# DLRM interaction tower: embedding lookups, pairwise dot products, three-layer MLP

A Trainium2 kernel in raw Bass, and a series of changes to it. Each change is traced through the code, then its result is given.

The asserts, `early`, `MOST_SMALL`, `cuts` and the 512-wide banks fix the sizes: four tiles of 128 samples and 27 features, namely the dense one, 17 large tables fetched by indirect DMA and 9 small tables looked up with one-hot matmuls. The tensor engine fills a ring of four banks in `bank_ps` in the order of the list `fills`, and the scalar engine empties them in that order, into `T` for the features; `bank_ready` and `bank_taken` count fills and takes. For each tile `gram` forms all dot products in `gram_ps`, and the vector engine transposes them into `z` and copies the diagonals into `pairs`. The pairs are transposed and multiplied through three layers, with the first hidden layer in `h1_ps` and the other two in the ring. Every order between engines, and between dependent vector instructions, comes from an explicit semaphore wait.

## The inputs

The reference program's inputs, by name, type and shape:

~~~text
r_dense: float32 [512, 128]
ids: int32 [512, 26]
tbl_0: float32 [1000, 128]
tbl_1: float32 [1000, 128]
tbl_2: float32 [125000, 128]
tbl_3: float32 [12500, 128]
tbl_4: float32 [1250, 128]
tbl_5: float32 [12500, 128]
tbl_6: float32 [12500, 128]
tbl_7: float32 [12500, 128]
tbl_8: float32 [1250, 128]
tbl_9: float32 [1250, 128]
tbl_10: float32 [1250, 128]
tbl_11: float32 [12500, 128]
tbl_12: float32 [1000, 128]
tbl_13: float32 [1250, 128]
tbl_14: float32 [1250, 128]
tbl_15: float32 [1250, 128]
tbl_16: float32 [1000, 128]
tbl_17: float32 [1000, 128]
tbl_18: float32 [1000, 128]
tbl_19: float32 [1000, 128]
tbl_20: float32 [1250, 128]
tbl_21: float32 [1250, 128]
tbl_22: float32 [1000, 128]
tbl_23: float32 [1000, 128]
tbl_24: float32 [12500, 128]
tbl_25: float32 [1250, 128]
W_top1: float32 [479, 512]
b_top1: float32 [512]
W_top2: float32 [512, 256]
b_top2: float32 [256]
W_top3: float32 [256, 1]
~~~

## The kernel

This version passes the check below.

~~~python
from contextlib import ExitStack
import numpy as np
import concourse.bass as bass
from concourse import mybir
F32 = mybir.dt.float32
F32R = mybir.dt.float32r
BF16 = mybir.dt.bfloat16
I32 = mybir.dt.int32
ALU = mybir.AluOpType
ACT = mybir.ActivationFunctionType
P = 128
SMALL_ROWS = 1024
MOST_SMALL = 9
ROWS_PER_PARTITION = 8
RING = 4
RAW = 3
AHEAD = 1
WARM_UP = 12
def slots_of(table_rows):
    small = [n for n, v in enumerate(table_rows) if v <= SMALL_ROWS and v % ROWS_PER_PARTITION == 0][:MOST_SMALL]
    large = [n for n in range(len(table_rows)) if n not in small]
    return large, small, [0] + [n + 1 for n in large] + [n + 1 for n in small]
def pair_rows(features):
    F = len(features)
    rows = []
    for i in range(F):
        for k in range(1, F // 2 + 1):
            a, b = sorted((features[i], features[(i + k) % F]))
            rows.append(a * F - a * (a + 1) // 2 + b - a - 1)
    return rows
def dlrm_tower(nc, dense, ids_pt, ids_small, tables, W1, b1, W2, b2, W3, out):
    B, D = dense.shape
    NT = B // P
    F = len(tables) + 1
    H1, H2 = W1.shape[1], W2.shape[1]
    N1, N2 = H1 // P, H2 // P
    K = F // 2
    PAIRS = F * K
    large, small, _ = slots_of([t.shape[0] for t in tables])
    NL, NS = len(large), len(small)
    RPP = ROWS_PER_PARTITION
    ZC = 3
    Z_PARTS = 3
    ZK = PAIRS // ZC
    PER = F // ZC
    assert F % 2 == 1 and F <= 32 and D == P and F % ZC == 0 and ZK <= P and PER + K <= F
    assert N1 == 4 and N2 == 2
    groups = [range(s, min(s + 4, NL + 1)) for s in range(0, NL + 1, 4)]
    NG = len(groups)
    early = 8
    cuts = [(12, 12, 12), (13, 14, 15), (16, 17, 20), (20, 20, 20)]
    def groups_around(t):
        behind, later, last = cuts[t]
        assert last >= min(NT, t + 2) * NG and early >= NG
        return range(cuts[t - 1][2] if t else early, behind), range(behind, later), range(later, last)
    fills = []
    for j in range(NS):
        fills += [("table", j)] + [("group", j - 1)] * (1 <= j <= early)
    for t in range(NT):
        behind, later, last = groups_around(t)
        fills += [("group", n) for n in behind]
        if t == NT - 1:
            fills += [("y", t - 1)]
        fills += [("pairs", t, c) for c in range(ZC)]
        fills += [("group", n) for n in later]
        if 1 <= t < NT - 1:
            fills += [("h2", t - 1, n) for n in range(N2)]
        if t == NT - 2:
            fills += [("group", n) for n in last[:-1]] + [("y", t - 1)]
            fills += [("h2", t, n) for n in range(AHEAD)] + [("group", last[-1])]
            fills += [("h2", t, n) for n in range(AHEAD, N2)]
        else:
            fills += [("group", n) for n in last]
            if t >= 1 and t < NT - 2:
                fills += [("y", t - 1)]
    fills += [("h2", NT - 1, n) for n in range(N2)] + [("y", NT - 1)]
    fill_of = {what: r for r, what in enumerate(fills)}
    with ExitStack() as ctx:
        def sb(name, shape, dt=F32):
            return ctx.enter_context(nc.sbuf_tensor(name, shape, dt))
        def sem(name):
            return ctx.enter_context(nc.semaphore(name))
        bank_ps = ctx.enter_context(nc.psum_tensor("bank_ps", [P, RING, 512], F32))
        gram_ps = ctx.enter_context(nc.psum_tensor("gram_ps", [P, 32, 32], F32))
        h1_ps = ctx.enter_context(nc.psum_tensor("h1_ps", [P, 2, 512], F32))
        index = sb("index", [P, NT, F - 1], I32)
        rows = sb("rows", [P, NT, NL, D])
        dense_sb = sb("dense_sb", [P, NT, D])
        T = sb("T", [P, B, F])
        ident = sb("ident", [P, P])
        row_id_i = sb("row_id_i", [P, RPP], I32)
        row_id = sb("row_id", [P, RPP])
        minus_row_id = sb("minus_row_id", [P, 1])
        one = sb("one", [P, 1])
        scratch = sb("scratch", [P, 1])
        warm = sb("warm", [P, 512], BF16)
        distance = sb("distance", [P, B])
        ids_bc = sb("ids_bc", [P, NS, B], I32)
        raw = sb("raw", [P, RAW, RPP * D])
        hi = sb("hi", [P, 2, RPP * D], F32R)
        lo = sb("lo", [P, 2, RPP * D], F32R)
        onehot = sb("onehot", [P, 2, RPP, B], F32R)
        z = sb("z", [P, F + K, 32])
        pairs = sb("pairs", [P, PAIRS])
        zt = sb("zt", [P, ZC, P])
        h1 = sb("h1", [P, N1, P])
        h2 = sb("h2", [P, N2, P])
        y = sb("y", [1, B])
        w1z = sb("w1z", [P, ZC, H1])
        w1d = sb("w1d", [P, H1])
        w2 = sb("w2", [P, N1, H2])
        w3 = sb("w3", [P, N2])
        bias1 = sb("bias1", [P, N1])
        bias2 = sb("bias2", [P, N2])
        index_in = sem("index_in")
        dense_in = sem("dense_in")
        weights_in = sem("weights_in")
        ids_in = [sem(f"ids_in{j}") for j in range(NS)]
        raw_in = [sem(f"raw_in{i}") for i in range(RAW)]
        rows_in = [sem(f"rows_in{n}") for n in range(NT * NG)]
        ident_zeroed = sem("ident_zeroed")
        ident_ready = sem("ident_ready")
        row_id_made = sem("row_id_made")
        row_id_ready = sem("row_id_ready")
        one_ready = sem("one_ready")
        warm_ready = sem("warm_ready")
        distance_ready = sem("distance_ready")
        gram_cleared = sem("gram_cleared")
        hi_ready = sem("hi_ready")
        lo_ready = sem("lo_ready")
        onehot_ready = sem("onehot_ready")
        last_onehot_ready = sem("last_onehot_ready")
        bank_ready = sem("bank_ready")
        bank_taken = sem("bank_taken")
        gram_ready = sem("gram_ready")
        z_ready = sem("z_ready")
        z_repeated = sem("z_repeated")
        pairs_ready = sem("pairs_ready")
        h1_done = sem("h1_done")
        h1_relu = sem("h1_relu")
        out_stored = sem("out_stored")
        block = ctx.enter_context(nc.Block())
        def table_rows(j):
            return tables[small[j]].shape[0] // RPP
        @block.sync
        def _(sp):
            sp.dma_start(index[:], ids_pt).then_inc(index_in, 16)
            def load_ids(j):
                sp.dma_start(ids_bc[:, j, :], ids_small[j:j + 1, :].broadcast_to([P, B])).then_inc(ids_in[j], 16)
            def load_table(j):
                if j >= RAW:
                    sp.wait_ge(lo_ready, j - RAW + 1)
                n = table_rows(j)
                src = tables[small[j]].rearrange("(p c) d -> p (c d)", c=RPP)
                cut = n // 16 * 16
                sp.dma_start(raw[0:cut, j % RAW, :], src[0:cut, :]).then_inc(raw_in[j % RAW], 16)
                sp.dma_start(raw[cut:n, j % RAW, :], src[cut:n, :]).then_inc(raw_in[j % RAW], 16)
            load_ids(0)
            load_table(0)
            load_ids(1)
            load_table(1)
            sp.dma_start(dense_sb[:], dense.rearrange("(t p) d -> p t d", p=P)).then_inc(dense_in, 16)
            for j in range(2, NS):
                load_ids(j)
                load_table(j)
            sp.dma_start(w1d[:], W1[PAIRS:PAIRS + D, :]).then_inc(weights_in, 16)
            sp.dma_start(w1z[0:ZK, :, :], W1[0:PAIRS, :].rearrange("(c p) n -> p c n", c=ZC)
                         ).then_inc(weights_in, 16)
            sp.dma_start(w2[:], W2.rearrange("(c p) n -> p c n", p=P)).then_inc(weights_in, 16)
            sp.dma_start(w3[:], W3).then_inc(weights_in, 16)
            sp.dma_start(bias1[:], b1).then_inc(weights_in, 16)
            sp.dma_start(bias2[:], b2).then_inc(weights_in, 16)
            sp.wait_ge(bank_taken, fill_of["y", NT - 1] + 1)
            sp.dma_start(out.rearrange("b o -> o b"), y[:]).then_inc(out_stored, 16)
            sp.wait_ge(out_stored, 16)
        WEIGHTS = 6 * 16
        @block.gpsimd
        def _(pool):
            nc.gpsimd.memset(ident[:], 0.0).then_inc(ident_zeroed, 1)
            pool.wait_ge(ident_zeroed, 1)
            nc.gpsimd.affine_select(out=ident[:], in_=ident[:], compare_op=ALU.not_equal, fill=1.0, base=0,
                                    pattern=[[-1, P]], channel_multiplier=1).then_inc(ident_ready, 1)
            nc.gpsimd.iota(row_id_i[:], pattern=[[1, RPP]], base=0, channel_multiplier=RPP
                           ).then_inc(row_id_made, 1)
            pool.wait_ge(index_in, 16)
            for t in range(NT):
                for g, slots in enumerate(groups):
                    for s in slots:
                        if s == 0:
                            continue
                        n = large[s - 1]
                        nc.gpsimd.indirect_dma_start(
                            out=rows[:, t, s - 1, :], out_offset=None, in_=tables[n],
                            in_offset=bass.IndirectOffsetOnAxis(ap=index[:, t, n:n + 1], axis=0),
                        ).then_inc(rows_in[t * NG + g], 16)
        def slot_columns(t, slots):
            return T[:, t * P:(t + 1) * P, slots[0]:slots[0] + len(slots)].rearrange("d b s -> d s b")
        @block.scalar
        def _(act):
            def high_part(j):
                act.wait_ge(raw_in[j % RAW], 32 * (j // RAW + 1))
                if j >= 2:
                    act.wait_ge(bank_ready, fill_of["table", j - 2] + 1)
                n = table_rows(j)
                nc.scalar.activation(hi[0:n, j % 2, :], raw[0:n, j % RAW, :], ACT.Copy).then_inc(hi_ready, 1)
            def take_table(j):
                r = fill_of["table", j]
                act.wait_ge(bank_ready, r + 1)
                nc.scalar.activation(T[:, :, NL + 1 + j], bank_ps[:, r % RING, :], ACT.Copy
                                     ).then_inc(bank_taken, 1)
            def take_group(n):
                r = fill_of["group", n]
                t, slots = n // NG, groups[n % NG]
                act.wait_ge(bank_ready, r + 1)
                nc.scalar.activation(
                    slot_columns(t, slots),
                    bank_ps[:, r % RING, 0:len(slots) * P].rearrange("d (s b) -> d s b", b=P),
                    ACT.Copy).then_inc(bank_taken, 1)
            def repeat_columns(t):
                act.wait_ge(z_ready, Z_PARTS * t + 1)
                nc.scalar.activation(z[:, F:F + K, :], z[:, 0:K, :], ACT.Copy).then_inc(z_repeated, 1)
            def take_pairs(t, c):
                r = fill_of["pairs", t, c]
                act.wait_ge(bank_ready, r + 1)
                if t >= 1:
                    act.wait_ge(h1_done, 2 * t)
                nc.scalar.activation(zt[0:ZK, c, :], bank_ps[0:ZK, r % RING, 0:P], ACT.Copy).then_inc(bank_taken, 1)
            def relu_h2(t, n):
                r = fill_of["h2", t, n]
                act.wait_ge(bank_ready, r + 1)
                if t >= 1:
                    act.wait_ge(bank_ready, fill_of["y", t - 1] + 1)
                nc.scalar.activation(h2[:, n, :], bank_ps[:, r % RING, 0:P], ACT.Relu, bias=bias2[:, n:n + 1]
                                     ).then_inc(bank_taken, 1)
            def take_y(t):
                r = fill_of["y", t]
                act.wait_ge(bank_ready, r + 1)
                nc.scalar.activation(y[:, t * P:(t + 1) * P], bank_ps[0:1, r % RING, 0:P], ACT.Copy
                                     ).then_inc(bank_taken, 1)
            def last_onehot(j):
                n = table_rows(j)
                c = RPP - 1
                act.wait_ge(ids_in[j], 16)
                if j >= 1:
                    act.wait_ge(last_onehot_ready, j)
                nc.scalar.activation(distance[0:n, :], ids_bc[0:n, j, :], ACT.Abs, bias=minus_row_id[0:n, :]
                                     ).then_inc(distance_ready, 1)
                act.wait_ge(distance_ready, j + 1)
                if j >= 2:
                    act.wait_ge(bank_ready, fill_of["table", j - 2] + 1)
                nc.scalar.activation(onehot[0:n, j % 2, c, :], distance[0:n, :], ACT.Relu, bias=one[0:n, :],
                                     scale=-1.0).then_inc(last_onehot_ready, 1)
            act.wait_ge(one_ready, 1)
            nc.scalar.activation(scratch[:], one[:], ACT.Copy)
            act.wait_ge(row_id_ready, 2)
            for j in range(2):
                high_part(j)
                last_onehot(j)
            for j in range(NS):
                take_table(j)
                if j + 2 < NS:
                    high_part(j + 2)
                if 1 <= j <= early:
                    take_group(j - 1)
                if j + 2 < NS:
                    last_onehot(j + 2)
            act.wait_ge(weights_in, WEIGHTS)
            for t in range(NT):
                behind, later, last = groups_around(t)
                for n in behind[:2]:
                    take_group(n)
                repeat_columns(t)
                for n in behind[2:]:
                    take_group(n)
                if t == NT - 1:
                    take_y(t - 1)
                for c in range(ZC):
                    take_pairs(t, c)
                for n in later:
                    take_group(n)
                if 1 <= t < NT - 1:
                    for n in range(N2):
                        relu_h2(t - 1, n)
                for n in last[:-1] if t == NT - 2 else last:
                    take_group(n)
                if 1 <= t < NT - 1:
                    take_y(t - 1)
                if t == NT - 2:
                    for n in range(AHEAD):
                        relu_h2(t, n)
                    take_group(last[-1])
                    for n in range(AHEAD, N2):
                        relu_h2(t, n)
            for n in range(N2):
                relu_h2(NT - 1, n)
            take_y(NT - 1)
        @block.vector
        def _(dve):
            nc.vector.memset(warm[:], 0.0).then_inc(warm_ready, 1)
            nc.vector.memset(one[:], 1.0).then_inc(one_ready, 1)
            nc.vector.memset(gram_ps[:], 0.0).then_inc(gram_cleared, 1)
            dve.wait_ge(row_id_made, 1)
            nc.vector.tensor_copy(row_id[:], row_id_i[:]).then_inc(row_id_ready, 1)
            nc.vector.tensor_scalar(minus_row_id[:], row_id_i[:, RPP - 1:RPP], -1.0, None, ALU.mult
                                    ).then_inc(row_id_ready, 1)
            dve.wait_ge(row_id_ready, 2)
            for j in range(NS):
                n = table_rows(j)
                dve.wait_ge(ids_in[j], 16)
                if j >= 2:
                    dve.wait_ge(bank_ready, fill_of["table", j - 2] + 1)
                for c in range(RPP - 1):
                    nc.vector.tensor_scalar(onehot[0:n, j % 2, c, :], ids_bc[0:n, j, :],
                                            row_id[0:n, c:c + 1], None, ALU.is_equal).then_inc(onehot_ready, 1)
                dve.wait_ge(hi_ready, j + 1)
                nc.vector.tensor_tensor(lo[0:n, j % 2, :], raw[0:n, j % RAW, :], hi[0:n, j % 2, :].bitcast(F32),
                                        ALU.subtract).then_inc(lo_ready, 1)
            dve.wait_ge(weights_in, WEIGHTS)
            def regroup(t):
                dve.wait_ge(gram_ready, t + 1)
                if t >= 1:
                    dve.wait_ge(pairs_ready, ZC * t)
                g = gram_ps[:].rearrange("p g j -> p j g")
                if t >= 1:
                    dve.wait_ge(z_repeated, t)
                nc.vector.transpose(z[:, 0:K, :], g[:, 0:K, :]).then_inc(z_ready, 1)
                nc.vector.transpose(z[:, K:PER + K, :], g[:, K:PER + K, :]).then_inc(z_ready, 1)
                nc.vector.transpose(z[:, PER + K:F, :], g[:, PER + K:F, :]).then_inc(z_ready, 1)
                if t >= 1:
                    dve.wait_ge(bank_ready, fill_of["pairs", t - 1, ZC - 1] + 1)
                for c in range(ZC):
                    if c <= 1:
                        dve.wait_ge(z_ready, Z_PARTS * t + 2 + c)
                    if c == 1:
                        dve.wait_ge(z_repeated, t + 1)
                    whole = z[:, :, :]
                    diagonals = bass.AP(whole.tensor, whole.offset + 32 + 33 * PER * c,
                                        [list(whole.ap[0]), [33, PER], [32, K]])
                    nc.vector.tensor_copy(pairs[:, c * ZK:(c + 1) * ZK].rearrange("b (i k) -> b i k", k=K),
                                          diagonals).then_inc(pairs_ready, 1)
            def relu_h1(t):
                for h in range(2):
                    dve.wait_ge(h1_done, 2 * t + h + 1)
                    if t >= 1:
                        dve.wait_ge(bank_ready, fill_of["h2", t - 1, N2 - 1] + 1)
                    for n in range(2 * h, 2 * h + 2):
                        nc.vector.tensor_scalar(h1[:, n, :], h1_ps[:, h, (n % 2) * P:(n % 2 + 1) * P],
                                                bias1[:, n:n + 1], 0.0, ALU.add, ALU.max).then_inc(h1_relu, 1)
            for t in range(NT):
                regroup(t)
                if 1 <= t < NT - 1:
                    relu_h1(t - 1)
                if t >= NT - 2:
                    relu_h1(t)
        @block.tensor
        def _(pe):
            def one_hot(j):
                r = fill_of["table", j]
                if r >= RING:
                    pe.wait_ge(bank_taken, r - RING + 1)
                n = table_rows(j)
                pe.wait_ge(hi_ready, j + 1)
                for c in range(RPP):
                    if c < RPP - 1:
                        pe.wait_ge(onehot_ready, (RPP - 1) * j + c + 1)
                    else:
                        pe.wait_ge(last_onehot_ready, j + 1)
                    nc.tensor.matmul(bank_ps[:, r % RING, :], hi[0:n, j % 2, c * D:(c + 1) * D],
                                     onehot[0:n, j % 2, c, :], start=(c == 0), stop=False)
                pe.wait_ge(lo_ready, j + 1)
                for c in range(RPP):
                    last = nc.tensor.matmul(bank_ps[:, r % RING, :], lo[0:n, j % 2, c * D:(c + 1) * D],
                                            onehot[0:n, j % 2, c, :], start=False, stop=(c == RPP - 1))
                last.then_inc(bank_ready, 1)
            def turn_group(n):
                r = fill_of["group", n]
                t, slots = n // NG, groups[n % NG]
                if n == 0:
                    pe.wait_ge(ident_ready, 1)
                    pe.wait_ge(dense_in, 16)
                pe.wait_ge(rows_in[n], 16 * sum(s > 0 for s in slots))
                if r >= RING:
                    pe.wait_ge(bank_taken, r - RING + 1)
                for i, s in enumerate(slots):
                    src = dense_sb[:, t, :] if s == 0 else rows[:, t, s - 1, :]
                    last = nc.tensor.transpose(bank_ps[:, r % RING, i * P:(i + 1) * P], src, ident[:])
                last.then_inc(bank_ready, 1)
            def gram(t):
                pe.wait_ge(bank_taken, max(fill_of["group", (t + 1) * NG - 1], fill_of["table", NS - 1]) + 1)
                if t == 0:
                    pe.wait_ge(gram_cleared, 1)
                else:
                    pe.wait_ge(z_ready, Z_PARTS * t)
                for g in range(32):
                    for q in range(4):
                        v = T[:, t * P + 32 * q + g, :]
                        last = nc.tensor.matmul(gram_ps[32 * q:32 * q + F, g, 0:F], v, v, start=True, stop=True)
                last.then_inc(gram_ready, 1)
            def turn_pairs(t, c):
                r = fill_of["pairs", t, c]
                pe.wait_ge(bank_taken, r - RING + 1)
                if t == 0:
                    for _ in range(1 if c == 0 else 1 if c == 1 else 0):
                        nc.tensor.matmul(bank_ps[:, r % RING, :], warm[:, 0:P], warm[:], start=True, stop=True)
                pe.wait_ge(pairs_ready, ZC * t + c + 1)
                nc.tensor.transpose(bank_ps[0:ZK, r % RING, 0:P], pairs[:, c * ZK:(c + 1) * ZK], ident[:]
                                    ).then_inc(bank_ready, 1)
            def h1_sums(n):
                return h1_ps[:, n // 2, (n % 2) * P:(n % 2 + 1) * P]
            def layer1_dense(t):
                pe.wait_ge(weights_in, WEIGHTS)
                for n in range(N1):
                    if t >= 1 and n % 2 == 0:
                        pe.wait_ge(h1_relu, N1 * (t - 1) + n + 2)
                    nc.tensor.matmul(h1_sums(n), w1d[:, n * P:(n + 1) * P], T[:, t * P:(t + 1) * P, 0],
                                     start=(n % 2 == 0), stop=False, skip_group_check=True)
            def layer1_pairs(t):
                for c in range(ZC):
                    pe.wait_ge(bank_taken, fill_of["pairs", t, c] + 1)
                    for n in range(N1):
                        last = nc.tensor.matmul(h1_sums(n), w1z[0:ZK, c, n * P:(n + 1) * P], zt[0:ZK, c, :],
                                                start=False, stop=(c == ZC - 1), skip_group_check=True)
                        if c == ZC - 1 and n % 2 == 1:
                            last.then_inc(h1_done, 1)
            def layer2(t, halves):
                for n in halves:
                    r = fill_of["h2", t, n]
                    pe.wait_ge(bank_taken, r - RING + 1)
                    for c in range(N1):
                        if n == 0:
                            pe.wait_ge(h1_relu, N1 * t + c + 1)
                        last = nc.tensor.matmul(bank_ps[:, r % RING, 0:P], w2[:, c, n * P:(n + 1) * P], h1[:, c, :],
                                                start=(c == 0), stop=(c == N1 - 1))
                    last.then_inc(bank_ready, 1)
            def layer3(t):
                r = fill_of["y", t]
                for c in range(N2):
                    pe.wait_ge(bank_taken, max(fill_of["h2", t, c], r - RING) + 1)
                    last = nc.tensor.matmul(bank_ps[0:1, r % RING, 0:P], w3[:, c:c + 1], h2[:, c, :],
                                            start=(c == 0), stop=(c == N2 - 1))
                last.then_inc(bank_ready, 1)
            pe.wait_ge(warm_ready, 1)
            for _ in range(WARM_UP):
                nc.tensor.matmul(bank_ps[:, 0, :], warm[:, 0:P], warm[:], start=True, stop=True)
            for j in range(NS):
                one_hot(j)
                if 1 <= j <= early:
                    turn_group(j - 1)
            layer1_dense(0)
            for t in range(NT):
                behind, later, last = groups_around(t)
                gram(t)
                for n in behind:
                    turn_group(n)
                if 1 <= t < NT - 1:
                    if t >= 2:
                        layer1_dense(t - 1)
                    layer1_pairs(t - 1)
                if t == NT - 1:
                    layer3(t - 1)
                    layer1_dense(t)
                for c in range(ZC):
                    turn_pairs(t, c)
                for n in later:
                    turn_group(n)
                if 1 <= t < NT - 1:
                    layer2(t - 1, range(N2))
                if t == NT - 2:
                    layer1_dense(t)
                    layer1_pairs(t)
                for n in last[:-1] if t == NT - 2 else last:
                    turn_group(n)
                if 1 <= t < NT - 1:
                    layer3(t - 1)
                if t == NT - 2:
                    layer2(t, range(AHEAD))
                    turn_group(last[-1])
                    layer2(t, range(AHEAD, N2))
            layer1_pairs(NT - 1)
            layer2(NT - 1, range(N2))
            layer3(NT - 1)
def kernel(**inputs):
    import concourse.bacc as bacc
    from concourse.bass_utils import run_bass_kernel_spmd
    ids = np.asarray(inputs["ids"])
    B, N = ids.shape
    tables = [np.ascontiguousarray(inputs[f"tbl_{n}"]) for n in range(N)]
    _, small, features = slots_of([t.shape[0] for t in tables])
    pairs = (N + 1) * N // 2
    W1 = np.asarray(inputs["W_top1"])
    arrays = {
        "dense": np.ascontiguousarray(inputs["r_dense"]),
        "ids_pt": np.ascontiguousarray(ids.reshape(B // P, P, N).transpose(1, 0, 2)),
        "ids_small": np.ascontiguousarray(ids[:, small].T),
        "W1": np.concatenate([W1[pair_rows(features)], W1[pairs:]], axis=0),
        "b1": np.ascontiguousarray(np.asarray(inputs["b_top1"]).reshape(-1, P).T),
        "W2": np.ascontiguousarray(inputs["W_top2"]),
        "b2": np.ascontiguousarray(np.asarray(inputs["b_top2"]).reshape(-1, P).T),
        "W3": np.ascontiguousarray(np.asarray(inputs["W_top3"]).reshape(-1, P).T),
    }
    arrays |= {f"tbl_{n}": t for n, t in enumerate(tables)}
    nc = bacc.Bacc("TRN2", target_bir_lowering=False, num_devices=1)
    args = {name: nc.dram_tensor(name, a.shape, mybir.dt.from_np(a.dtype), kind="ExternalInput").ap()
            for name, a in arrays.items()}
    out = nc.dram_tensor("y_out", (B, 1), F32, kind="ExternalOutput").ap()
    dlrm_tower(nc, args["dense"], args["ids_pt"], args["ids_small"], [args[f"tbl_{n}"] for n in range(N)],
               args["W1"], args["b1"], args["W2"], args["b2"], args["W3"], out)
    r = run_bass_kernel_spmd(nc, [arrays], core_ids=[0])
    return r.results[0]["y_out"]
~~~

## The check

Each version is built for the chip and then run in the instruction-level simulator with its race detector on. The run must end, and the outputs must be finite and agree with the reference within bounds. A version can fail by a data race (a PSUM bank conflict among them), a semaphore race, a deadlock, NaN or inf, wrong values, a read of memory that it has not written, or a refusal by the build. The simulator fills memory that was never written with NaN and refuses most reads of bytes that still belong to an earlier tile.

## Change 1, to the kernel above

~~~diff
--- before.py
+++ after.py
@@ -40,7 +40,6 @@
     NL, NS = len(large), len(small)
     RPP = ROWS_PER_PARTITION
     ZC = 3
-    Z_PARTS = 3
     ZK = PAIRS // ZC
     PER = F // ZC
     assert F % 2 == 1 and F <= 32 and D == P and F % ZC == 0 and ZK <= P and PER + K <= F
@@ -55,7 +54,7 @@
         return range(cuts[t - 1][2] if t else early, behind), range(behind, later), range(later, last)
     fills = []
     for j in range(NS):
-        fills += [("table", j)] + [("group", j - 1)] * (1 <= j <= early)
+        fills += [("table", j)] + [("group", j)] * (j < early)
     for t in range(NT):
         behind, later, last = groups_around(t)
         fills += [("group", n) for n in behind]
@@ -113,6 +112,7 @@
         bias1 = sb("bias1", [P, N1])
         bias2 = sb("bias2", [P, N2])
         index_in = sem("index_in")
+        first_dense_in = sem("first_dense_in")
         dense_in = sem("dense_in")
         weights_in = sem("weights_in")
         ids_in = [sem(f"ids_in{j}") for j in range(NS)]
@@ -157,9 +157,11 @@
                 sp.dma_start(raw[cut:n, j % RAW, :], src[cut:n, :]).then_inc(raw_in[j % RAW], 16)
             load_ids(0)
             load_table(0)
+            sp.dma_start(dense_sb[:, 0, :], dense[0:P, :]).then_inc(dense_in, 16)
             load_ids(1)
             load_table(1)
-            sp.dma_start(dense_sb[:], dense.rearrange("(t p) d -> p t d", p=P)).then_inc(dense_in, 16)
+            sp.dma_start(dense_sb[:, 1:NT, :], dense[P:B, :].rearrange("(t p) d -> p t d", p=P)
+                         ).then_inc(dense_in, 16)
             for j in range(2, NS):
                 load_ids(j)
                 load_table(j)
@@ -217,7 +219,7 @@
                     bank_ps[:, r % RING, 0:len(slots) * P].rearrange("d (s b) -> d s b", b=P),
                     ACT.Copy).then_inc(bank_taken, 1)
             def repeat_columns(t):
-                act.wait_ge(z_ready, Z_PARTS * t + 1)
+                act.wait_ge(z_ready, 2 * t + 1)
                 nc.scalar.activation(z[:, F:F + K, :], z[:, 0:K, :], ACT.Copy).then_inc(z_repeated, 1)
             def take_pairs(t, c):
                 r = fill_of["pairs", t, c]
@@ -260,8 +262,8 @@
                 take_table(j)
                 if j + 2 < NS:
                     high_part(j + 2)
-                if 1 <= j <= early:
-                    take_group(j - 1)
+                if j < early:
+                    take_group(j)
                 if j + 2 < NS:
                     last_onehot(j + 2)
             act.wait_ge(weights_in, WEIGHTS)
@@ -324,13 +326,12 @@
                 if t >= 1:
                     dve.wait_ge(z_repeated, t)
                 nc.vector.transpose(z[:, 0:K, :], g[:, 0:K, :]).then_inc(z_ready, 1)
-                nc.vector.transpose(z[:, K:PER + K, :], g[:, K:PER + K, :]).then_inc(z_ready, 1)
-                nc.vector.transpose(z[:, PER + K:F, :], g[:, PER + K:F, :]).then_inc(z_ready, 1)
+                nc.vector.transpose(z[:, K:F, :], g[:, K:F, :]).then_inc(z_ready, 1)
                 if t >= 1:
                     dve.wait_ge(bank_ready, fill_of["pairs", t - 1, ZC - 1] + 1)
                 for c in range(ZC):
-                    if c <= 1:
-                        dve.wait_ge(z_ready, Z_PARTS * t + 2 + c)
+                    if c == 0:
+                        dve.wait_ge(z_ready, 2 * t + 2)
                     if c == 1:
                         dve.wait_ge(z_repeated, t + 1)
                     whole = z[:, :, :]
@@ -377,7 +378,8 @@
                 t, slots = n // NG, groups[n % NG]
                 if n == 0:
                     pe.wait_ge(ident_ready, 1)
-                    pe.wait_ge(dense_in, 16)
+                if 0 in slots:
+                    pe.wait_ge(dense_in, 32 if t else 16)
                 pe.wait_ge(rows_in[n], 16 * sum(s > 0 for s in slots))
                 if r >= RING:
                     pe.wait_ge(bank_taken, r - RING + 1)
@@ -390,7 +392,7 @@
                 if t == 0:
                     pe.wait_ge(gram_cleared, 1)
                 else:
-                    pe.wait_ge(z_ready, Z_PARTS * t)
+                    pe.wait_ge(z_ready, 2 * t)
                 for g in range(32):
                     for q in range(4):
                         v = T[:, t * P + 32 * q + g, :]
@@ -398,11 +400,8 @@
                 last.then_inc(gram_ready, 1)
             def turn_pairs(t, c):
                 r = fill_of["pairs", t, c]
+                pe.wait_ge(pairs_ready, ZC * t + c + 1)
                 pe.wait_ge(bank_taken, r - RING + 1)
-                if t == 0:
-                    for _ in range(1 if c == 0 else 1 if c == 1 else 0):
-                        nc.tensor.matmul(bank_ps[:, r % RING, :], warm[:, 0:P], warm[:], start=True, stop=True)
-                pe.wait_ge(pairs_ready, ZC * t + c + 1)
                 nc.tensor.transpose(bank_ps[0:ZK, r % RING, 0:P], pairs[:, c * ZK:(c + 1) * ZK], ident[:]
                                     ).then_inc(bank_ready, 1)
             def h1_sums(n):
@@ -444,8 +443,8 @@
                 nc.tensor.matmul(bank_ps[:, 0, :], warm[:, 0:P], warm[:], start=True, stop=True)
             for j in range(NS):
                 one_hot(j)
-                if 1 <= j <= early:
-                    turn_group(j - 1)
+                if j < early:
+                    turn_group(j)
             layer1_dense(0)
             for t in range(NT):
                 behind, later, last = groups_around(t)
~~~

The change splits the load of `dense_sb` into two copies that both count on `dense_in`, merges two transposes in `regroup`, drops the warm matmuls in `turn_pairs`, and puts group j right after table j. Two things are to be checked: whether `dense_in` at 16 means that `dense_sb[:, 0, :]` has landed, and whether `fills` and the scalar and tensor programs list tables and groups in the same order.

The copy into `dense_sb[:, 0, :]` and the copy into `dense_sb[:, 1:NT, :]` each add 16 to `dense_in`. Between them SP issues `load_ids(1)` and `load_table(1)`, and `sp.wait_ge(lo_ready, j - RAW + 1)` applies only from j = 3, so both copies can be in flight together. The Trainium skill, page "DMA: Bandwidth & Descriptors", says that a copy's 16 is counted by engines that finish independently. Both copies span 128 partitions and use 16 engines. Eight engines that are through with both copies bring the count to 16 while the other eight have landed nothing. `pe.wait_ge(dense_in, 32 if t else 16)` then passes for group 0, and its transpose reads parts of `dense_sb[:, 0, :]` that have not arrived.

`fills` now runs table 0, group 0, up to table 7, group 7, then table 8. The scalar loop runs `take_table(j)` and `take_group(j)` for j below 8, and the tensor loop `one_hot(j)` and `turn_group(j)`. These orders agree, so the wait on the shared `dense_in` is what breaks.

Verdict: it fails with a semaphore race.

Result: the version failed with a semaphore race.

~~~text
SemaphoreRace: PE (I-742) waits for semaphore $102 dense_in >= 16, which can be met by SP (I-56) (incremented it to 16) and also by SP (I-60) (incremented it to 32): on hardware the wait may pass after either.
~~~

## Change 2, to the kernel above

~~~diff
--- before.py
+++ after.py
@@ -40,7 +40,6 @@
     NL, NS = len(large), len(small)
     RPP = ROWS_PER_PARTITION
     ZC = 3
-    Z_PARTS = 3
     ZK = PAIRS // ZC
     PER = F // ZC
     assert F % 2 == 1 and F <= 32 and D == P and F % ZC == 0 and ZK <= P and PER + K <= F
@@ -55,7 +54,7 @@
         return range(cuts[t - 1][2] if t else early, behind), range(behind, later), range(later, last)
     fills = []
     for j in range(NS):
-        fills += [("table", j)] + [("group", j - 1)] * (1 <= j <= early)
+        fills += [("table", j)] + [("group", j)] * (j < early)
     for t in range(NT):
         behind, later, last = groups_around(t)
         fills += [("group", n) for n in behind]
@@ -113,6 +112,7 @@
         bias1 = sb("bias1", [P, N1])
         bias2 = sb("bias2", [P, N2])
         index_in = sem("index_in")
+        first_dense_in = sem("first_dense_in")
         dense_in = sem("dense_in")
         weights_in = sem("weights_in")
         ids_in = [sem(f"ids_in{j}") for j in range(NS)]
@@ -157,9 +157,11 @@
                 sp.dma_start(raw[cut:n, j % RAW, :], src[cut:n, :]).then_inc(raw_in[j % RAW], 16)
             load_ids(0)
             load_table(0)
+            sp.dma_start(dense_sb[:, 0, :], dense[0:P, :]).then_inc(first_dense_in, 16)
             load_ids(1)
             load_table(1)
-            sp.dma_start(dense_sb[:], dense.rearrange("(t p) d -> p t d", p=P)).then_inc(dense_in, 16)
+            sp.dma_start(dense_sb[:, 1:NT, :], dense[P:B, :].rearrange("(t p) d -> p t d", p=P)
+                         ).then_inc(dense_in, 16)
             for j in range(2, NS):
                 load_ids(j)
                 load_table(j)
@@ -217,7 +219,7 @@
                     bank_ps[:, r % RING, 0:len(slots) * P].rearrange("d (s b) -> d s b", b=P),
                     ACT.Copy).then_inc(bank_taken, 1)
             def repeat_columns(t):
-                act.wait_ge(z_ready, Z_PARTS * t + 1)
+                act.wait_ge(z_ready, 2 * t + 1)
                 nc.scalar.activation(z[:, F:F + K, :], z[:, 0:K, :], ACT.Copy).then_inc(z_repeated, 1)
             def take_pairs(t, c):
                 r = fill_of["pairs", t, c]
@@ -260,8 +262,8 @@
                 take_table(j)
                 if j + 2 < NS:
                     high_part(j + 2)
-                if 1 <= j <= early:
-                    take_group(j - 1)
+                if j < early:
+                    take_group(j)
                 if j + 2 < NS:
                     last_onehot(j + 2)
             act.wait_ge(weights_in, WEIGHTS)
@@ -324,15 +326,14 @@
                 if t >= 1:
                     dve.wait_ge(z_repeated, t)
                 nc.vector.transpose(z[:, 0:K, :], g[:, 0:K, :]).then_inc(z_ready, 1)
-                nc.vector.transpose(z[:, K:PER + K, :], g[:, K:PER + K, :]).then_inc(z_ready, 1)
-                nc.vector.transpose(z[:, PER + K:F, :], g[:, PER + K:F, :]).then_inc(z_ready, 1)
+                nc.vector.transpose(z[:, K:F, :], g[:, K:F, :]).then_inc(z_ready, 1)
                 if t >= 1:
                     dve.wait_ge(bank_ready, fill_of["pairs", t - 1, ZC - 1] + 1)
                 for c in range(ZC):
+                    if c == 1:
+                        nc.vector.transpose(z[:, F:F + K, :], g[:, 0:K, :]).then_inc(z_ready, 1)
                     if c <= 1:
-                        dve.wait_ge(z_ready, Z_PARTS * t + 2 + c)
-                    if c == 1:
-                        dve.wait_ge(z_repeated, t + 1)
+                        dve.wait_ge(z_ready, 2 * t + c + 1)
                     whole = z[:, :, :]
                     diagonals = bass.AP(whole.tensor, whole.offset + 32 + 33 * PER * c,
                                         [list(whole.ap[0]), [33, PER], [32, K]])
@@ -344,8 +345,9 @@
                     if t >= 1:
                         dve.wait_ge(bank_ready, fill_of["h2", t - 1, N2 - 1] + 1)
                     for n in range(2 * h, 2 * h + 2):
-                        nc.vector.tensor_scalar(h1[:, n, :], h1_ps[:, h, (n % 2) * P:(n % 2 + 1) * P],
-                                                bias1[:, n:n + 1], 0.0, ALU.add, ALU.max).then_inc(h1_relu, 1)
+                        last = nc.vector.tensor_scalar(h1[:, n, :], h1_ps[:, h, (n % 2) * P:(n % 2 + 1) * P],
+                                                       bias1[:, n:n + 1], 0.0, ALU.add, ALU.max)
+                    last.then_inc(h1_relu, 1)
             for t in range(NT):
                 regroup(t)
                 if 1 <= t < NT - 1:
@@ -390,7 +392,7 @@
                 if t == 0:
                     pe.wait_ge(gram_cleared, 1)
                 else:
-                    pe.wait_ge(z_ready, Z_PARTS * t)
+                    pe.wait_ge(z_ready, 2 * t)
                 for g in range(32):
                     for q in range(4):
                         v = T[:, t * P + 32 * q + g, :]
@@ -398,11 +400,8 @@
                 last.then_inc(gram_ready, 1)
             def turn_pairs(t, c):
                 r = fill_of["pairs", t, c]
+                pe.wait_ge(pairs_ready, ZC * t + c + 1)
                 pe.wait_ge(bank_taken, r - RING + 1)
-                if t == 0:
-                    for _ in range(1 if c == 0 else 1 if c == 1 else 0):
-                        nc.tensor.matmul(bank_ps[:, r % RING, :], warm[:, 0:P], warm[:], start=True, stop=True)
-                pe.wait_ge(pairs_ready, ZC * t + c + 1)
                 nc.tensor.transpose(bank_ps[0:ZK, r % RING, 0:P], pairs[:, c * ZK:(c + 1) * ZK], ident[:]
                                     ).then_inc(bank_ready, 1)
             def h1_sums(n):
@@ -444,8 +443,8 @@
                 nc.tensor.matmul(bank_ps[:, 0, :], warm[:, 0:P], warm[:], start=True, stop=True)
             for j in range(NS):
                 one_hot(j)
-                if 1 <= j <= early:
-                    turn_group(j - 1)
+                if j < early:
+                    turn_group(j)
             layer1_dense(0)
             for t in range(NT):
                 behind, later, last = groups_around(t)
~~~

The change splits the `dense_sb` load over two semaphores, has the vector engine also transpose into `z[:, F:F + K, :]`, increments `h1_relu` once per half, and moves groups one table earlier. Two things are to be checked: whether the counts awaited on `z_ready` and `h1_relu` match the increments in `regroup` and `relu_h1`, and whether `turn_group` reads `dense_sb[:, 0, :]` only after its copy has landed.

At tile 0 the first transpose writes blocks 0 to 12 of `z` and brings `z_ready` to 1; the second writes blocks 13 to 26 and brings it to 2. The c = 0 copy waits for `2 * t + c + 1`, which is 1. Its pattern starts at element 32 and has nine entries at step 33 by thirteen at step 32, so it ends at element 680, in block 21. The Trainium skill, page "VectorE: DVE Perf Modes", says that program order alone does not make a read after a write on this engine safe and that a semaphore does. Blocks 13 to 21 have none: a data race. The c = 1 copy later repeats it on blocks 27 to 30.

`h1_relu` gains 2 per tile, yet `layer2(0)` waits for up to 4 before `layer1_pairs(1)` is issued, so the tensor engine would stop there. That stop needs tile 0's pairs, so the race comes first.

`turn_group(0)` waits for `dense_in`, the second copy's count. Both copies use all 16 engines, and an engine's increment lands after its earlier writes, so 16 covers `dense_sb[:, 0, :]`.

Verdict: it fails with a data race.

Result: the version failed with a data race.

~~~text
RaceCondition: Single-core race (core 0)
READ(z) without proper synchronization with prior op WRITE(z) which is DVE instruction #79, but this READ is only synchronized with DVE instructions through #78.
Prior Instruction I-630 : DVE StreamTranspose out=[dt.float32@z_set+416:[[1280, 128], [1, 448]]] in=[dt.float32@gram_ps_set+13:[[1024, 128], [1, 14], [32, 32]]]  update:S[z_ready]++1
Current Instruction I-632 : DVE TensorCopy wait:S[z_ready]>=1 out=[dt.float32@pairs_set:[[351, 128], [1, 117]]] in=[dt.float32@z_set+32:[[1280, 128], [33, 9], [32, 13]]]  update:S[pairs_ready]++1
~~~

## Change 3, to the kernel above

~~~diff
--- before.py
+++ after.py
@@ -19,7 +19,7 @@
 def slots_of(table_rows):
     small = [n for n, v in enumerate(table_rows) if v <= SMALL_ROWS and v % ROWS_PER_PARTITION == 0][:MOST_SMALL]
     large = [n for n in range(len(table_rows)) if n not in small]
-    return large, small, [0] + [n + 1 for n in large] + [n + 1 for n in small]
+    return large, small, [n + 1 for n in large] + [0] + [n + 1 for n in small]
 def pair_rows(features):
     F = len(features)
     rows = []
@@ -38,9 +38,9 @@
     PAIRS = F * K
     large, small, _ = slots_of([t.shape[0] for t in tables])
     NL, NS = len(large), len(small)
+    DENSE = NL
     RPP = ROWS_PER_PARTITION
     ZC = 3
-    Z_PARTS = 3
     ZK = PAIRS // ZC
     PER = F // ZC
     assert F % 2 == 1 and F <= 32 and D == P and F % ZC == 0 and ZK <= P and PER + K <= F
@@ -55,7 +55,7 @@
         return range(cuts[t - 1][2] if t else early, behind), range(behind, later), range(later, last)
     fills = []
     for j in range(NS):
-        fills += [("table", j)] + [("group", j - 1)] * (1 <= j <= early)
+        fills += [("table", j)] + [("group", j)] * (j < early)
     for t in range(NT):
         behind, later, last = groups_around(t)
         fills += [("group", n) for n in behind]
@@ -186,11 +186,11 @@
             for t in range(NT):
                 for g, slots in enumerate(groups):
                     for s in slots:
-                        if s == 0:
+                        if s == DENSE:
                             continue
-                        n = large[s - 1]
+                        n = large[s]
                         nc.gpsimd.indirect_dma_start(
-                            out=rows[:, t, s - 1, :], out_offset=None, in_=tables[n],
+                            out=rows[:, t, s, :], out_offset=None, in_=tables[n],
                             in_offset=bass.IndirectOffsetOnAxis(ap=index[:, t, n:n + 1], axis=0),
                         ).then_inc(rows_in[t * NG + g], 16)
         def slot_columns(t, slots):
@@ -217,7 +217,7 @@
                     bank_ps[:, r % RING, 0:len(slots) * P].rearrange("d (s b) -> d s b", b=P),
                     ACT.Copy).then_inc(bank_taken, 1)
             def repeat_columns(t):
-                act.wait_ge(z_ready, Z_PARTS * t + 1)
+                act.wait_ge(z_ready, 2 * t + 1)
                 nc.scalar.activation(z[:, F:F + K, :], z[:, 0:K, :], ACT.Copy).then_inc(z_repeated, 1)
             def take_pairs(t, c):
                 r = fill_of["pairs", t, c]
@@ -260,8 +260,8 @@
                 take_table(j)
                 if j + 2 < NS:
                     high_part(j + 2)
-                if 1 <= j <= early:
-                    take_group(j - 1)
+                if j < early:
+                    take_group(j)
                 if j + 2 < NS:
                     last_onehot(j + 2)
             act.wait_ge(weights_in, WEIGHTS)
@@ -324,13 +324,12 @@
                 if t >= 1:
                     dve.wait_ge(z_repeated, t)
                 nc.vector.transpose(z[:, 0:K, :], g[:, 0:K, :]).then_inc(z_ready, 1)
-                nc.vector.transpose(z[:, K:PER + K, :], g[:, K:PER + K, :]).then_inc(z_ready, 1)
-                nc.vector.transpose(z[:, PER + K:F, :], g[:, PER + K:F, :]).then_inc(z_ready, 1)
+                nc.vector.transpose(z[:, K:F, :], g[:, K:F, :]).then_inc(z_ready, 1)
                 if t >= 1:
                     dve.wait_ge(bank_ready, fill_of["pairs", t - 1, ZC - 1] + 1)
                 for c in range(ZC):
-                    if c <= 1:
-                        dve.wait_ge(z_ready, Z_PARTS * t + 2 + c)
+                    if c == 0:
+                        dve.wait_ge(z_ready, 2 * t + 2)
                     if c == 1:
                         dve.wait_ge(z_repeated, t + 1)
                     whole = z[:, :, :]
@@ -377,12 +376,13 @@
                 t, slots = n // NG, groups[n % NG]
                 if n == 0:
                     pe.wait_ge(ident_ready, 1)
+                if DENSE in slots:
                     pe.wait_ge(dense_in, 16)
-                pe.wait_ge(rows_in[n], 16 * sum(s > 0 for s in slots))
+                pe.wait_ge(rows_in[n], 16 * sum(s != DENSE for s in slots))
                 if r >= RING:
                     pe.wait_ge(bank_taken, r - RING + 1)
                 for i, s in enumerate(slots):
-                    src = dense_sb[:, t, :] if s == 0 else rows[:, t, s - 1, :]
+                    src = dense_sb[:, t, :] if s == DENSE else rows[:, t, s, :]
                     last = nc.tensor.transpose(bank_ps[:, r % RING, i * P:(i + 1) * P], src, ident[:])
                 last.then_inc(bank_ready, 1)
             def gram(t):
@@ -390,7 +390,7 @@
                 if t == 0:
                     pe.wait_ge(gram_cleared, 1)
                 else:
-                    pe.wait_ge(z_ready, Z_PARTS * t)
+                    pe.wait_ge(z_ready, 2 * t)
                 for g in range(32):
                     for q in range(4):
                         v = T[:, t * P + 32 * q + g, :]
@@ -398,11 +398,8 @@
                 last.then_inc(gram_ready, 1)
             def turn_pairs(t, c):
                 r = fill_of["pairs", t, c]
+                pe.wait_ge(pairs_ready, ZC * t + c + 1)
                 pe.wait_ge(bank_taken, r - RING + 1)
-                if t == 0:
-                    for _ in range(1 if c == 0 else 1 if c == 1 else 0):
-                        nc.tensor.matmul(bank_ps[:, r % RING, :], warm[:, 0:P], warm[:], start=True, stop=True)
-                pe.wait_ge(pairs_ready, ZC * t + c + 1)
                 nc.tensor.transpose(bank_ps[0:ZK, r % RING, 0:P], pairs[:, c * ZK:(c + 1) * ZK], ident[:]
                                     ).then_inc(bank_ready, 1)
             def h1_sums(n):
@@ -412,7 +409,7 @@
                 for n in range(N1):
                     if t >= 1 and n % 2 == 0:
                         pe.wait_ge(h1_relu, N1 * (t - 1) + n + 2)
-                    nc.tensor.matmul(h1_sums(n), w1d[:, n * P:(n + 1) * P], T[:, t * P:(t + 1) * P, 0],
+                    nc.tensor.matmul(h1_sums(n), w1d[:, n * P:(n + 1) * P], T[:, t * P:(t + 1) * P, DENSE],
                                      start=(n % 2 == 0), stop=False, skip_group_check=True)
             def layer1_pairs(t):
                 for c in range(ZC):
@@ -444,8 +441,8 @@
                 nc.tensor.matmul(bank_ps[:, 0, :], warm[:, 0:P], warm[:], start=True, stop=True)
             for j in range(NS):
                 one_hot(j)
-                if 1 <= j <= early:
-                    turn_group(j - 1)
+                if j < early:
+                    turn_group(j)
             layer1_dense(0)
             for t in range(NT):
                 behind, later, last = groups_around(t)
~~~

The change moves the dense feature from slot 0 to slot `DENSE`, after the large tables, merges two transposes in `regroup`, drops the warm matmuls in `turn_pairs`, and puts group j right after table j. Two things are to be checked: whether `layer1_dense(0)` reads the `DENSE` column of `T` only after `take_group` has written it, and whether `slots_of` lists features in the order of the columns of `T`.

`DENSE` is 17, and `groups` cuts slots 0 to 17 into fours, so slot 17 lies in group 4 beside slot 16. `fills` runs table 0, group 0, up to table 8, with group 4 at fill 9 and table 8 at fill 16. The scalar engine, a strict FIFO, takes banks in that order. `one_hot(8)` waits for `bank_taken` at 13, so fill 9 is in `T` before `layer1_dense(0)`, issued behind it, reads column 17. For later tiles `gram(t)` is issued before `layer1_dense(t)` and waits for group 5t + 4.

`tables[large[s]]` goes through `rows[:, t, s, :]` to column s, 0 to 16; dense goes to 17; `take_table` writes `NL + 1 + j`, 18 to 26. `slots_of` returns large, 0, small: the same 27 places, by which `pair_rows` picks rows of `W1`.

In `regroup` the c = 0 copy waits for 2t + 2, both transposes, and c = 1 waits for `z_repeated`; `repeat_columns` (2t + 1) and `gram` (2t) count two per tile as well. The warm matmuls wrote only bank columns that the pair transpose overwrites or `take_pairs` leaves unread.

Verdict: it passes the check.

Result: the version passed the check.

## Change 4, to the kernel above

~~~diff
--- before.py
+++ after.py
@@ -260,19 +260,18 @@
                 take_table(j)
                 if j + 2 < NS:
                     high_part(j + 2)
-                if 1 <= j <= early:
-                    take_group(j - 1)
+                if j < early:
+                    take_group(j)
                 if j + 2 < NS:
                     last_onehot(j + 2)
             act.wait_ge(weights_in, WEIGHTS)
             for t in range(NT):
                 behind, later, last = groups_around(t)
-                for n in behind[:2]:
-                    take_group(n)
-                repeat_columns(t)
-                for n in behind[2:]:
+                for n in behind:
                     take_group(n)
                 if t == NT - 1:
+                    for n in range(N2):
+                        relu_h2(t - 1, n)
                     take_y(t - 1)
                 for c in range(ZC):
                     take_pairs(t, c)
@@ -281,7 +280,7 @@
                 if 1 <= t < NT - 1:
                     for n in range(N2):
                         relu_h2(t - 1, n)
-                for n in last[:-1] if t == NT - 2 else last:
+                for n in last:
                     take_group(n)
                 if 1 <= t < NT - 1:
                     take_y(t - 1)
~~~

The change edits only the scalar engine's program: it takes group j right after table j, removes the call of `repeat_columns`, adds `relu_h2` calls in the last tile, and takes all of `last` in one loop. Two things are to be checked: whether the scalar engine takes each bank once and in the order of `fills`, and whether `z_repeated` reaches every count that `regroup` waits for.

`fills` still runs table 0, table 1, group 0, table 2, group 1, up to table 8 at fill 15 and group 7 at fill 16. The scalar loop now takes table 0, group 0, table 1, group 1, up to table 7, group 7, and only then table 8. Its sixteenth increment of `bank_taken` is therefore group 7, and table 8 is the seventeenth.

`gram(0)` waits for the larger of group 4 (fill 10) and table 8 (fill 15), plus 1, which is 16. That count now arrives before `take_table(8)` has written `T[:, :, NL + 1 + j]`, column 26. `v = T[:, t * P + 32 * q + g, :]` spans all 27 columns, so the matmul can read a column of `T` that is not yet written.

`repeat_columns` is no longer called, so `z_repeated` stays at 0 and `dve.wait_ge(z_repeated, t + 1)` would block `regroup(0)`. In tile 2 `last[-1]`, group 19, is also taken twice, and tile 3 takes tile 2's `h2` again. All of these lie behind `gram(0)`: `regroup(0)` first waits for its `gram_ready`.

Verdict: it reads memory that it has not written, or goes out of bounds.

Result: the version read memory that it had not written, or went out of bounds.

~~~text
RuntimeError: Attempt to read data for sbuf tensor T (id: 9) accessed memory that's partially uninitialized
~~~

## Change 5, on top of change 3

~~~diff
--- before.py
+++ after.py
@@ -19,7 +19,7 @@
 def slots_of(table_rows):
     small = [n for n, v in enumerate(table_rows) if v <= SMALL_ROWS and v % ROWS_PER_PARTITION == 0][:MOST_SMALL]
     large = [n for n in range(len(table_rows)) if n not in small]
-    return large, small, [n + 1 for n in large] + [0] + [n + 1 for n in small]
+    return large, small, [0] + [n + 1 for n in large] + [n + 1 for n in small]
 def pair_rows(features):
     F = len(features)
     rows = []
@@ -38,7 +38,6 @@
     PAIRS = F * K
     large, small, _ = slots_of([t.shape[0] for t in tables])
     NL, NS = len(large), len(small)
-    DENSE = NL
     RPP = ROWS_PER_PARTITION
     ZC = 3
     ZK = PAIRS // ZC
@@ -113,6 +112,7 @@
         bias1 = sb("bias1", [P, N1])
         bias2 = sb("bias2", [P, N2])
         index_in = sem("index_in")
+        first_dense_in = sem("first_dense_in")
         dense_in = sem("dense_in")
         weights_in = sem("weights_in")
         ids_in = [sem(f"ids_in{j}") for j in range(NS)]
@@ -157,9 +157,11 @@
                 sp.dma_start(raw[cut:n, j % RAW, :], src[cut:n, :]).then_inc(raw_in[j % RAW], 16)
             load_ids(0)
             load_table(0)
+            sp.dma_start(dense_sb[:, 0, :], dense[0:P, :]).then_inc(first_dense_in, 16)
             load_ids(1)
             load_table(1)
-            sp.dma_start(dense_sb[:], dense.rearrange("(t p) d -> p t d", p=P)).then_inc(dense_in, 16)
+            sp.dma_start(dense_sb[:, 1:NT, :], dense[P:B, :].rearrange("(t p) d -> p t d", p=P)
+                         ).then_inc(dense_in, 16)
             for j in range(2, NS):
                 load_ids(j)
                 load_table(j)
@@ -186,11 +188,11 @@
             for t in range(NT):
                 for g, slots in enumerate(groups):
                     for s in slots:
-                        if s == DENSE:
+                        if s == 0:
                             continue
-                        n = large[s]
+                        n = large[s - 1]
                         nc.gpsimd.indirect_dma_start(
-                            out=rows[:, t, s, :], out_offset=None, in_=tables[n],
+                            out=rows[:, t, s - 1, :], out_offset=None, in_=tables[n],
                             in_offset=bass.IndirectOffsetOnAxis(ap=index[:, t, n:n + 1], axis=0),
                         ).then_inc(rows_in[t * NG + g], 16)
         def slot_columns(t, slots):
@@ -376,13 +378,13 @@
                 t, slots = n // NG, groups[n % NG]
                 if n == 0:
                     pe.wait_ge(ident_ready, 1)
-                if DENSE in slots:
-                    pe.wait_ge(dense_in, 16)
-                pe.wait_ge(rows_in[n], 16 * sum(s != DENSE for s in slots))
+                if 0 in slots:
+                    pe.wait_ge(dense_in if t else first_dense_in, 16)
+                pe.wait_ge(rows_in[n], 16 * sum(s > 0 for s in slots))
                 if r >= RING:
                     pe.wait_ge(bank_taken, r - RING + 1)
                 for i, s in enumerate(slots):
-                    src = dense_sb[:, t, :] if s == DENSE else rows[:, t, s, :]
+                    src = dense_sb[:, t, :] if s == 0 else rows[:, t, s - 1, :]
                     last = nc.tensor.transpose(bank_ps[:, r % RING, i * P:(i + 1) * P], src, ident[:])
                 last.then_inc(bank_ready, 1)
             def gram(t):
@@ -409,7 +411,7 @@
                 for n in range(N1):
                     if t >= 1 and n % 2 == 0:
                         pe.wait_ge(h1_relu, N1 * (t - 1) + n + 2)
-                    nc.tensor.matmul(h1_sums(n), w1d[:, n * P:(n + 1) * P], T[:, t * P:(t + 1) * P, DENSE],
+                    nc.tensor.matmul(h1_sums(n), w1d[:, n * P:(n + 1) * P], T[:, t * P:(t + 1) * P, 0],
                                      start=(n % 2 == 0), stop=False, skip_group_check=True)
             def layer1_pairs(t):
                 for c in range(ZC):
~~~

The change returns the dense feature to slot 0 and splits the load of `dense_sb` into two copies, one counted on `first_dense_in` and the other on `dense_in`. Two things are to be checked: whether `turn_group` waits, for each tile, on the semaphore of the copy that fills the part of `dense_sb` it reads, and whether every use of a slot number in `rows`, `T` and `slots_of` agrees.

Slot 0 lies only in `groups[0]`, so groups 0, 5, 10 and 15 read `dense_sb`. Group 0 has t = 0 and waits for 16 on `first_dense_in`; the other three wait for 16 on `dense_in`. The copy of `dense[0:P, :]` alone counts on the first and fills `dense_sb[:, 0, :]`; the copy of `dense[P:B, :]` alone counts on the second and fills tiles 1 to 3. With one copy per semaphore, 16 is that copy's full count, so each transpose reads data that has landed.

Pool gathers `tables[large[s - 1]]` into `rows[:, t, s - 1, :]`, and `turn_group` reads the same index; group 0 counts 3 gathers (48) and group 4 counts 2 (32). `T` holds dense at 0, large at 1 to 17 and small at 18 to 26, which is the order of `slots_of`. `layer1_dense` reads column 0. For tile 0 that is group 0, fill 1, and `one_hot(8)` ahead of it waits for `bank_taken` at 13. For later tiles `gram(t)`, issued earlier, waits for group 5t + 4, taken after group 5t.

Verdict: it passes the check.

Result: the version passed the check.
